# A change to a kernel

A Trainium2 kernel in raw Bass. Each change is traced through the code before it is run; then its result is given, and at the end why.

## The inputs

From the reference program:

~~~python
kernel_name = 'mk_gps_d1_gnn_r8_853ba5'
~~~

The reference program's inputs, by name, type and shape:

~~~text
x: float32 [12500, 256]
src: int32 [200000]
dst: int32 [200000]
L0_gnn_w1: float32 [256, 256]
L0_gnn_b1: float32 [256]
L0_gnn_gamma: float32 [256]
L0_gnn_beta: float32 [256]
L0_gnn_w2: float32 [256, 256]
L0_gnn_b2: float32 [256]
L0_gnn_w_gcn: float32 [256, 256]
L0_gnn_b_gcn: float32 [256]
L0_mix_wq: float32 [256, 256]
L0_mix_bq: float32 [256]
L0_mix_wk: float32 [256, 256]
L0_mix_bk: float32 [256]
L0_mix_wv: float32 [256, 256]
L0_mix_bv: float32 [256]
L0_mix_wo: float32 [256, 256]
L0_mix_bo: float32 [256]
L0_ffn_W_gat: float32 [256, 16]
L0_ffn_att_src: float32 [4, 4]
L0_ffn_att_dst: float32 [4, 4]
L0_ffn_b_gat: float32 [16]
L0_ffn_ln_gamma: float32 [16]
L0_ffn_ln_beta: float32 [16]
L0_ffn_W1: float32 [4, 256, 512]
L0_ffn_b1: float32 [4, 512]
L0_ffn_W2: float32 [4, 512, 256]
L0_ffn_b2: float32 [4, 256]
L0_ffn_edge_index: int32 [2, 131072]
~~~

## The kernel

This version passes the check below. Parts that the changes do not touch are left out, as marked.

~~~python
from contextlib import ExitStack, nullcontext
import concourse.bass as bass
from concourse import mybir
F32 = mybir.dt.float32
I32 = mybir.dt.int32
U32 = mybir.dt.uint32
U16 = mybir.dt.uint16
BF16 = mybir.dt.bfloat16
ALU = mybir.AluOpType
ACT = mybir.ActivationFunctionType
AX = mybir.AxisListType
N = 12500
D = 256
P = 128
TN = 125
NT = N // TN
SUB = 4
BN = SUB * TN
NB = N // BN
# ... lines 20 to 26 left out
HALVES = 2
ROUND = BATCH * HALVES
def steps_for(edges, unit):
    most = (edges + NT * P * unit) // P
    return -(-most // ROUND) * ROUND
UNIT_GCN = 1
S_GCN = steps_for(E_GCN, UNIT_GCN)
G_GCN = -(-S_GCN // P)
NE, FF = 4, 512
MC = FF // P
GH = 4
BIG = 1e30
# ... lines 39 to 44 stand in the diff
LIST = P * GC
LOW, TOP = 10, 17
EARLY = 21
HEAD = 2
def blocks(eng, body):
    with eng.Fori(0, NB // 2) as i:
        body(i * 2, i, 0)
        body(i * 2 + 1, i, 1)
    if NB % 2:
        body(NB - 1, NB // 2, 0)
class Mem:
    def __init__(self, nc, ctx):
        self.nc, self.ctx, self.sems, self.kept = nc, ctx, [], []
        ctx.callback(self.clear)
    def clear(self):
        if not self.sems + self.kept:
            return
        with self.nc.Block() as block:
            @block.gpsimd
            def _(pool):
                for s in self.sems + self.kept:
# ... lines 66 to 68 left out
    def sb(self, name, shape, dt=F32):
        return self.ctx.enter_context(self.nc.sbuf_tensor(name, shape, dt))
    def ps(self, name, shape, dt=F32):
        return self.ctx.enter_context(self.nc.psum_tensor(name, shape, dt))
    def sem(self, name):
        self.sems.append(self.nc.alloc_semaphore(name))
        return self.sems[-1]
    def gather_sem(self, name):
        self.kept.append(self.nc.alloc_semaphore(name))
        return self.kept[-1]
    def dram(self, name, shape, dt=F32):
        return self.nc.dram_tensor(name, shape, dt).ap()
def constants(nc, m, K):
    K.ident = m.sb("ident", [P, P])
    K.ones = m.sb("ones", [P, P])
    K.before = m.sb("before", [P, P])
    K.iota = m.sb("iota", [P, P])
    K.iota_h = m.sb("iota_h", [P, P], BF16)
    K.head = m.sb("head", [P, P])
    K.part = m.sb("part", [P, 1])
# ... lines 89 to 120 left out
def rows_in_two(sp, out, src, sem):
    for p0, p1 in ((0, 120), (120, TN)):
        sp.dma_start(out[p0:p1], src[p0:p1]).then_inc(sem, 16)
def places(nc, K, tag, n_part, cols, tile_h, cnt_all, base, place, unsorted=None):
    with ExitStack() as ctx:
# ... lines 126 to 135 left out
        counted, summed, chain, placed, marked, ranked, kept = (m.sem(tag + x) for x in (
            "_counted", "_summed", "_chain", "_placed", "_marked", "_ranked", "_kept"))
        q = slice(0, n_part)
        with nc.Block() as block:
            @block.vector
            def _(dve):
                with where(dve, unsorted):
# ... lines 143 to 164 left out
                    def keep(t, e, r):
                        dve.wait_ge(ranked, t + 1)
                        dve.wait_ge(kept, t + 1)
                        dve.sem_inc(passed, 1)
                        dve.copy_predicated(place_f[q], eq[q, e], run[q, r]).then_inc(kept, 1)
                    dve.sem_inc(kept, 1)
# ... lines 171 to 173 left out
                    with dve.Fori(0, (NT - 4) // 6) as i:
                        for j in range(6):
                            t = i * 6 + j
                            dve.wait_ge(kept, t + 1)
                            mark(t + 2, (j + 2) % 3)
                            sum_up(t + 1, (j + 1) % 3, (j + 1) % 2)
                            keep(t, j % 3, j % 2)
                    for t in range((NT - 4) // 6 * 6, NT):
                        dve.wait_ge(kept, t + 1)
# ... lines 183 to 186 left out
                        keep(t, t % 3, t % 2)
                    dve.wait_ge(kept, NT + 1)
# ... lines 189 to 199 left out
class Scatter:
# ... lines 201 to 206 left out
    def run(self, pool, first, rounds):
        q = self.q
        def one(i, h):
            c = (i + first) * (BATCH * HALVES) + h * BATCH
# ... lines 211 to 235 left out
    K.unsorted = m.sb("unsorted", [1, 1], I32)
    K.gcn_pay = m.sb("gcn_pay", [P, GCN_C, 2], I32)
    K.gcn_tile = m.sb("gcn_tile", [P, GCN_C], BF16)
    K.gcn_node = m.sb("gcn_node", [P, GCN_C], BF16)
# ... lines 240 to 245 left out
        after = m.sb("after", [P, 1], I32)
# ... lines 247 to 301 left out
def first_half(nc, K, A):
# ... lines 303 to 306 left out
    with ExitStack() as ctx:
# ... lines 308 to 311 left out
        b1c = m.sb("b1c", [P, KC])
        b2c = m.sb("b2c", [P, KC])
        b2r = m.sb("b2r", [P, KC, P])
        on = K.so_x[:, 0, 0:TN * HB].bitcast(BF16).rearrange("p (s n b) -> p s n b", s=2, b=HB)
        ot = K.so_x[:, 1, 0:NT * HB].bitcast(BF16).rearrange("p (s b n) -> p s b n", s=2, b=HB)
        number = K.so_own[:, 0:TN * HB // 2].bitcast(BF16).rearrange("p (n b) -> p n b", b=HB)
        xin = m.sb("a_xin", [P, 3, SUB, D])
        xn = m.sb("a_xn", [P, 2, SUB, D])
        xnT = m.sb("a_xnT", [P, 2, KC, BN])
        st6 = m.sb("a_st6", [P, 2, SUB, 6])
        mv = m.sb("a_mv", [P, 2, SUB, 2])
        rs = m.sb("a_rs", [P, 2, SUB, 2])
# ... lines 324 to 338 stand in the diff
        def hT(k):
            return K.acc[:].rearrange("p (k j) f -> p k (j f)", j=SUB)[:, k, 0:KC * BN].rearrange("p (c n) -> p c n", c=KC)
        with nc.Block() as block:
            @block.sync
            def _(sp):
                def load(k):
                    if k >= 3:
                        sp.wait_ge(xn_s, (k - 2) * SUB)
                    rows_in_two(sp, xin[:, k % 3], A.x[k * BN:(k + 1) * BN].rearrange("(j p) f -> p j f", p=TN), x_in[k % 3])
                load(0)
                for t, a in ((w1T, A.w1T), (w2, A.w2), (wgT, A.wgT)):
                    sp.dma_start(t[:], a.rearrange("(c p) o -> p c o", p=P)).then_inc(w_s, 16)
                with nc.allow_non_contiguous_dma(reason="biases"):
                    for t, a in ((b1c, A.b1), (b2c, A.b2)):
# ... lines 353 to 358 stand in the diff
                    sp.wait_ge(xnT_s, (k + 1) * KC)
# ... lines 360 to 365 stand in the diff
                    pe.wait_ge(node_s, r + 1)
                    pe.wait_ge(tile_s, r + 1)
                    for b in range(HB):
                        mm = pe.matmul(pdeg[0:NT, 0, q], ot[0:c, r % 2, b], on[0:c, r % 2, :, b], start=r == 0 and b == 0,
                                       stop=r == rounds - 1 and b == HB - 1)
                    mm.then_inc(used, 1)
                def turn(k):
                    pe.wait_ge(xn_s, (k + 1) * SUB)
                    if k:
                        pe.wait_ge(xnT_s, k * KC)
                    for ch in range(KC):
                        for j in range(SUB):
# ... lines 378 to 407 left out
                pe.wait_ge(deg_s, 1)
                pe.transpose(pdeg[q, 1, 0:NT], by_tile[0:NT], K.ident[0:NT, 0:NT]).then_inc(both_s, 1)
                pe.wait_ge(deg_s, 3)
                pe.matmul(pb[:, D:D + NT], K.ones[q], K.degree[q], start=True, stop=True).then_inc(both_s, 1)
            @block.scalar
            def _(act):
# ... lines 414 to 418 left out
                for k in range(NB):
# ... lines 420 to 427 left out
                    for o in range(KC):
                        act.wait_ge(h_s, k * KC + o + 1)
                        act.activation(hT(k)[:, o], ph[:, o, 0:BN], ACT.Identity, bias=b1c[:, o:o + 1]).then_inc(hT_s, 1)
                act.wait_ge(deg_s, 2)
                act.activation(deg[q], deg[q], ACT.Sqrt).then_inc(root_s, 1)
            @block.vector
            def _(dve):
                def onehot(r):
# ... lines 436 to 438 left out
                    dve.tensor_tensor(on[0:c, r % 2], number[0:c], K.gcn_node[0:c, cols].unsqueeze(1).to_broadcast([c, TN, HB]),
                                      ALU.is_equal).then_inc(node_s, 1)
                    wide = [c, HB, NT]
                    dve.tensor_tensor(ot[0:c, r % 2], K.iota_h[0:c, 0:NT].unsqueeze(1).to_broadcast(wide),
                                      K.gcn_tile[0:c, cols].unsqueeze(2).to_broadcast(wide), ALU.is_equal).then_inc(tile_s, 1)
# ... lines 444 to 453 left out
                def normalise(k):
                    s = k % 2
                    dve.wait_ge(root_s, k + 1)
                    dve.reciprocal(rs[q, s, :, 0], rs[q, s, :, 1]).then_inc(rec_s, 1)
                    dve.wait_ge(rec_s, k + 1)
                    if k >= 2:
                        dve.wait_ge(turned, (k - 1) * KC)
                    for j in range(SUB):
                        dve.tensor_scalar(xn[q, s, j], xin[q, k % 3, j], mv[q, s, j, 0:1], rs[q, s, j, 0:1],
                                          ALU.subtract, ALU.mult).then_inc(xn_s, 1)
                def of_h(k):
# ... lines 465 to 470 stand in the diff
                statistics(0)
                normalise(0)
                for k in range(NB):
                    if k:
                        onehot(k * each)
                    if k + 1 < NB:
                        statistics(k + 1)
                    onehot(k * each + 1)
                    if k + 1 < NB:
                        normalise(k + 1)
                    onehot(k * each + 2)
# ... lines 482 to 488 left out
                dve.tensor_copy(by_tile[0:NT], pdeg[0:NT, 0, q]).then_inc(deg_s, 1)
                of_h(NB - 1)
                dve.wait_ge(both_s, 3)
                dve.tensor_scalar(deg[q], pdeg[q, 1, 0:NT], 1.0, None, ALU.add).then_inc(deg_s, 1)
                dve.tensor_copy(K.degree[q], pdeg[q, 1, 0:NT]).then_inc(deg_s, 1)
                dve.wait_ge(stat_s, NB * KC)
# ... lines 495 to 499 left out
                dve.reciprocal(K.dinv[q], deg[q]).then_inc(v, 1)
# ... lines 501 to 504 left out
def table_rows(nc, K, A):
    with ExitStack() as ctx:
# ... lines 507 to 517 left out
        G = G_GCN
# ... lines 519 to 529 left out
        first = m.sb("t_first", [P, G])
# ... lines 531 to 539 left out
        def hT(k):
            return K.acc[:].rearrange("p (k j) f -> p k (j f)", j=SUB)[:, k, 0:KC * BN].rearrange("p (c n) -> p c n", c=KC)
        with nc.Block() as block:
            @block.sync
            def _(sp):
# ... lines 545 to 547 left out
                for k in range(NB):
# ... lines 549 to 556 left out
                    rows_in_two(sp, K.table[k * BN:(k + 1) * BN].rearrange("(j p) f -> p j f", p=TN),
# ... lines 558 to 568 left out
            def _(pe):
# ... lines 570 to 586 left out
                for k in range(NB):
                    product(k)
                    if k in at:
                        turn(at.index(k))
            @block.scalar
            def _(act):
# ... lines 593 to 595 left out
                def relu(k):
                    if k >= 2:
                        act.wait_ge(px_s, (k - 1) * 2)
                    for c in range(KC):
                        act.activation(r[:, k % 2, c], hT(k)[:, c], ACT.Relu, bias=shift[:, c:c + 1],
                                       scale=scale[:, c:c + 1]).then_inc(relu_s, 1)
                def rows(k):
# ... lines 603 to 607 left out
                for k in range(NB):
                    if k + 1 < NB:
                        relu(k + 1)
                    rows(k)
            @block.vector
            def _(dve):
# ... lines 614 to 640 left out
                st = step[:].unsqueeze(2).to_broadcast(both)
                done(dve.tensor_tensor(ended[:], ch_end[:].unsqueeze(1).to_broadcast(both), st, ALU.is_le))
                done(dve.tensor_tensor(mine[:], ch_start[:].unsqueeze(1).to_broadcast(both), st, ALU.is_le))
                done(dve.tensor_tensor(mine[:], mine[:], ended[:], ALU.subtract))
                done(dve.tensor_tensor(mine[:], mine[:], over[:].unsqueeze(1).to_broadcast(both), ALU.mult))
                done(dve.tensor_reduce(first[:], mine[:], AX.X, ALU.add))
                done(dve.scalar_tensor_tensor(first[:], step[:], float(P), first[:], ALU.mult, ALU.add))
# ... lines 648 to 650 left out
                ins = dve.tensor_scalar(first_i[:], first[:], float(E_GCN), None, ALU.min)
# ... lines 652 to 662 left out
                def take(g):
                    dve.wait_ge(turned, g + 1)
                    dve.tensor_copy(K.gcn_srcT[:, g * P:(g + 1) * P], ptr[:, g % 2, 0]).then_inc(used, 1)
                    dve.tensor_copy(K.gcn_dstT[:, g * P:(g + 1) * P], ptr[:, g % 2, 1]).then_inc(used, 1)
                for k in range(NB):
                    for a in range(2):
# ... lines 669 to 672 left out
                        dve.tensor_tensor(tmp[q, k % 2, two], px[q, k % 2, two],
                                          K.b_both[q].unsqueeze(1).to_broadcast([TN, 2, D]), ALU.add).then_inc(tmp_s, 1)
                    if k + 1 in at:
                        split_up(at.index(k + 1))
                    if k - 1 in at:
                        take(at.index(k - 1))
# ... lines 679 to 683 left out
def gather_mix(nc, K, A):
    RING, HB = 4, 16
    with ExitStack() as ctx:
        m = Mem(nc, ctx)
        rows = m.sb("g_rows", [P, RING, 4, D])
# ... lines 689 to 747 left out
        first = m.sb("so_first", [P, 4])
# ... lines 749 to 761 left out
        K.goes, K.opens, K.cut = (flat[:, 4 * HALF - (i + 1) * GC:4 * HALF - i * GC] for i in range(3))
        K.gat_src = own[:, 0:GC].bitcast(U32)
        with nc.Block() as block:
            @block.gpsimd
            def _(pool):
                pool.iota(loops, [[-1, HALF]], base=E_GAT - 1, channel_multiplier=-HALF).then_inc(made, 1)
                pool.iota(odd[:], [[1, 1]], base=0, channel_multiplier=1).then_inc(made, 1)
                for g in range(S_GCN // 4):
                    if g >= RING:
                        pool.wait_ge(mm_s, 2 * (g - RING + 1))
                    for j in range(4):
                        pool.indirect_dma_start(out=rows[:, g % RING, j], out_offset=None, in_=K.table,
# ... lines 774 to 777 left out
            def _(sp):
# ... lines 779 to 782 left out
                sp.dma_start(bv, A.bv.rearrange("(a c o) -> a c o", a=1, c=KC).to_broadcast([P, KC, P])).then_inc(w_s, 16)
# ... lines 784 to 788 left out
                def load(k):
                    if k >= 2:
                        sp.wait_ge(kv_s, (k - 1) * SUB)
                    sp.dma_start(xnT[:, k % 2], K.xnT_d[k]).then_inc(in_n[k % 2], 16)
                def load2(k):
# ... lines 794 to 798 left out
                    rows_in_two(sp, xo[:, k % 2], A.x[k * BN:(k + 1) * BN].rearrange("(j p) f -> p j f", p=TN), in_x[k % 2])
                load(0)
                load(1)
                for k in range(NB):
                    sp.wait_ge(qf_s, (k + 1) * KC)
                    sp.dma_start(K.qT_d[k], qf[:, k % 2]).then_inc(out_q[k % 2], 16)
                    if k + 2 < NB:
                        load(k + 2)
# ... lines 807 to 811 left out
                for k in range(NB):
# ... lines 813 to 820 left out
                    rows_in_two(sp, K.pre_d[k], xo[:, k % 2], out_x[k % 2])
# ... lines 822 to 827 left out
            def _(pe):
                def gathered(p):
                    g, j = divmod(p, 2)
# ... lines 831 to 835 left out
                    for b in range(2):
                        mm = pe.matmul(ps[q, p % 4, b], hot[:, g % 4, 2 * j + b], rows[:, g % RING, 2 * j + b],
# ... lines 838 to 912 left out
                def degrees(i):
                    r, b0 = divmod(4 * i, HB)
# ... lines 915 to 965 left out
                for p in range(SLOTS):
                    gathered(p)
                    k, r = divmod(p - MIX1, W1)
# ... lines 969 to 976 left out
                    k, r = divmod(p - MIX2, W2)
# ... lines 978 to 989 left out
            def _(act):
# ... lines 991 to 1065 left out
                for p in range(SLOTS):
                    k, r = divmod(p - MIX1, W1)
# ... lines 1068 to 1072 left out
                    k, r = divmod(p - MIX2, W2)
# ... lines 1074 to 1078 left out
            def _(dve):
                def build(g):
# ... lines 1081 to 1083 left out
                    dve.tensor_tensor(hot[:, g % 4], K.iota[:, q].unsqueeze(1).to_broadcast(shape),
                                      K.gcn_dstT[:, 4 * g:4 * g + 4].unsqueeze(2).to_broadcast(shape), ALU.is_equal
# ... lines 1086 to 1106 left out
                def middle(i):
# ... lines 1108 to 1114 left out
                    if i == 2:
# ... lines 1116 to 1121 left out
                        dve.tensor_tensor(zc[:], mask[:], kvs[:, :, P:P + 1].to_broadcast([P, KC, 8]), ALU.mult).then_inc(mid_s, 1)
# ... lines 1123 to 1152 left out
                def degrees(i):
                    r, at = divmod(i, W3)
# ... lines 1155 to 1159 left out
                    if at == 0:
                        dve.tensor_tensor(on[:, r % 2], number, node_h[:, cols].unsqueeze(1).to_broadcast([P, TN, HB]),
                                          ALU.is_equal).then_inc(node_s, 1)
                    else:
                        wide = [P, HB, NT]
                        dve.tensor_tensor(ot[:, r % 2], K.iota_h[:, 0:NT].unsqueeze(1).to_broadcast(wide),
                                          tile_h[:, cols].unsqueeze(2).to_broadcast(wide), ALU.is_equal).then_inc(tile_s, 1)
                def numbers(i):
# ... lines 1168 to 1174 left out
                    if i == 2:
                        dve.tensor_copy(number[:], K.iota_h[:, q].unsqueeze(2).to_broadcast([P, TN, HB])).then_inc(id_s, 1)
                        dve.wait_ge(id_s, 4)
                def sorter():
# ... lines 1179 to 1196 left out
                    step(dve.tensor_scalar(o16[:, :, 0], loops, float(N - 1), None, ALU.min), wait=False)
# ... lines 1198 to 1260 left out
                def lists():
# ... lines 1262 to 1279 left out
                    then(dve.tensor_reduce(first[:, 0:1], col, AX.X, ALU.min))
                    yield
                    then(dve.tensor_scalar(K.whole[:], first[:, 0:1], float(GC), -BIG, ALU.is_lt, ALU.mult))
                    then(dve.tensor_scalar(first[:, 0:1], first[:, 0:1], float(GC), None, ALU.min))
                    then(dve.scalar_tensor_tensor(first[:, 1:2], K.part[:], float(GC), first[:, 0:1], ALU.mult, ALU.add))
                    then(dve.tensor_scalar(first[:, 2:3], K.part[:], float(1 - GC), float(LIST + 1), ALU.mult, ALU.add))
                    then(dve.tensor_scalar(first[:, 3:4], first[:, 0:1], 0.5, None, ALU.is_lt))
                    then(dve.tensor_tensor(first[:, 2:3], first[:, 2:3], first[:, 3:4], ALU.mult))
                    then(dve.scalar_tensor_tensor(K.gat_head[:, 1:2], first[:, 1:2], -1.0, first[:, 2:3], ALU.add, ALU.add))
# ... lines 1289 to 1300 left out
                for p in range(SLOTS):
# ... lines 1302 to 1306 left out
                    k, r = divmod(p - MIX1, W1)
# ... lines 1308 to 1313 left out
                    k, r = divmod(p - MIX2, W2)
# ... lines 1315 to 1342 left out
def second_norm(nc, K, A):
    with ExitStack() as ctx:
# ... lines 1345 to 1356 left out
        trow = m.sb("c_trow", [P, NT, TROW])
        ptr = m.ps("c_ptr", [P, 2, KC, 512])
        ph = m.ps("c_ph", [P, 2, 512])
        S = {n: m.sem("c_" + n) for n in (
            "w", "x1", "st", "mv", "eps", "root", "rec", "xf", "turned", "xfT", "h", "h_sb", "prod", "row", "trow", "out", "pass")}
# ... lines 1362 to 1364 left out
        with nc.Block() as block:
            @block.sync
            def _(sp):
                sp.dma_start(wg[:], A.W_gat.rearrange("(c p) o -> p c o", p=P)).then_inc(S["w"], 16)
                for n, a in enumerate((A.att_src, A.att_dst)):
                    sp.dma_start(att[:, n], a.rearrange("(o h) e -> o (h e)", o=1).to_broadcast([P, GW])
                                 ).then_inc(S["w"], 16)
                def load(k, i, s):
                    sp.wait_ge(S["x1"], k * SUB + SUB)
                    for p0, p1 in ((0, 120), (120, TN)):
                        sp.dma_start(pre[p0:p1, s], K.pre_d[bass.ds(k, 1)].rearrange("a p j f -> p (a j) f")[p0:p1]
                                     ).then_inc(l_in[s], 16)
# ... lines 1377 to 1383 left out
                                 ).then_inc(xf_s[s], 16)
                load(0, 0, 0)
                load(1, 0, 1)
                with sp.Fori(0, (NB - 3) // 2) as i:
                    for s in range(2):
                        load(i * 2 + 2 + s, i + 1, s)
                        store(i * 2 + s, i, s)
                load(NB - 1, 0, 0)
                store(NB - 3, 0, 0)
                store(NB - 2, 0, 1)
                store(NB - 1, 0, 0)
                for s in range(2):
# ... lines 1396 to 1402 stand in the diff
                dve.sem_inc(S["x1"], 2 * SUB)
                dve.wait_ge(S["w"], 16 * 3)
                def statistics(k, i, s):
                    dve.wait_ge(l_in[s], i * 32 + 32)
                    dve.wait_ge(x1_s[s], i * 32)
                    for j in range(SUB):
                        t = k * SUB + j
                        dve.scalar_tensor_tensor(x1[0:TN, s, j], K.acc[0:TN, bass.ds(t, 1), :].rearrange("p a f -> p (a f)"),
                                                 K.dinv[0:TN, bass.ds(t, 1)], pre[0:TN, s, j], ALU.mult, ALU.add
                                                 ).then_inc(S["x1"], 1)
                    dve.wait_ge(S["x1"], k * SUB + 3 * SUB)
                    for j in range(SUB):
# ... lines 1415 to 1441 left out
                dve.tensor_copy(trow[0:TN, :, 0:GW], hg[0:TN]).then_inc(S["row"], 1)
                for a, out in ((0, trow[0:TN, :, GW:ROW]), (1, trow[0:TN, :, ROW:TROW])):
                    dve.tensor_tensor(prod[0:TN], hg[0:TN], att[0:TN, a].unsqueeze(1).to_broadcast(shape), ALU.mult
# ... lines 1445 to 1448 left out
                dve.sem_inc(S["trow"], 1)
# ... lines 1450 to 1485 left out
class Expert:
# ... lines 1487 to 1490 left out
        self.b2 = m.sb("f_b2", [P, NE, D])
        self.xfT = m.sb("f_xfT", [P, 2, KC, BN])
        self.hh = m.sb("f_hh", [P, 2, MC, BN])
    def up(self, pe, ph, s, e, o):
        for c in range(KC):
            mm = pe.matmul(ph[:, o, 0:BN], self.w1[:, e, c, o * P:(o + 1) * P], self.xfT[:, s, c],
                           start=c == 0, stop=c == KC - 1)
        return mm
    def down(self, pe, py, e, j):
        for c in range(MC):
            mm = pe.matmul(py[0:TN, e % 2, j // 2, (j % 2) * D:(j % 2 + 1) * D], self.hh[:, e % 2, c, j * TN:(j + 1) * TN],
# ... lines 1502 to 1515 stand in the diff
        e_ = m.sb("n_e", [P, GH, W])
        mx = m.sb("n_mx", [P, 2, GH, W + 1])
        wf = m.sb("n_wf", [P, 2, GH, W])
        x = m.sb("n_x", [P, GW, W])
        o_ = m.sb("n_o", [P, 2, W, TROW])
        x1 = m.sb("p_x1", [P, 2, SUB, D])
        xb = m.sb("p_xb", [P, SUB, D])
        ob = m.sb("p_ob", [P, 2, SUB, NE, D])
        ph = m.ps("p_ph", [P, MC, 512])
        py = m.ps("p_py", [P, 2, 2, 512])
        head_s, v, exp_s, max_s, eaten, zeroed = (m.sem("n_" + s) for s in ("head", "v", "exp", "max", "eaten", "zeroed"))
        w_s, up_s, hh_s, down_s, xb_s, ob_s = (m.sem("p_" + s) for s in ("w", "up", "hh", "down", "xb", "ob"))
# ... lines 1528 to 1531 left out
        kept = [m.sem(f"p_kept{s}") for s in range(2)]
        TO_EXP, ALL = 15, 36
        OBS = NE * 2
        with nc.Block() as block:
            @block.gpsimd
            def _(pool):
                pool.indirect_dma_start(out=first[:], out_offset=None, in_=K.gtab,
                                        in_offset=bass.IndirectOffsetOnAxis(ap=K.gat_head[:, 0:1], axis=0)
                                        ).then_inc(head_s, 16)
                for c in range(chunks):
                    if c >= 3:
                        pool.wait_ge(eaten, c - 2)
                    for j in range(W):
                        pool.indirect_dma_start(out=rows[:, c % 3, j], out_offset=None, in_=K.gtab,
                                                in_offset=bass.IndirectOffsetOnAxis(
                                                    ap=K.gat_src[:, c * W + j:c * W + j + 1], axis=0)
                                                ).then_inc(got[c % 3], 16)
            @block.sync
            def _(sp):
                def load(k):
                    s = k % 2
                    if k >= 2:
                        sp.wait_ge(up_s, (k - 1) * NE * MC)
                    sp.dma_start(X.xfT[:, s], K.xfT_d[k].rearrange("p c n -> p c n")).then_inc(in_x[s], 16)
                    if k >= 2:
                        sp.wait_ge(xb_s, (k - 1) * NE)
                    rows_in_two(sp, x1[:, s], K.x1_d[k], in_1[s])
                def keep(c):
                    sp.wait_ge(v, (c + 1) * ALL)
                    sp.wait_ge(max_s, c + 1)
                    sp.dma_start(K.gout[0:LIST].rearrange("(p c) f -> p c f", p=P)[:, c * W:(c + 1) * W], o_[:, c % 2]
                                 ).then_inc(stored[c % 2], 16)
                for e in range(NE):
                    sp.dma_start(X.w1[:, e], A.W1[e].rearrange("(c p) o -> p c o", p=P)).then_inc(w_s, 16)
                    sp.dma_start(X.w2[:, e], A.W2[e].rearrange("(c p) o -> p c o", p=P)).then_inc(w_s, 16)
                    sp.dma_start(X.b2[:, e], A.b2f[e:e + 1].to_broadcast([P, D])).then_inc(w_s, 16)
                    with nc.allow_non_contiguous_dma(reason="biases"):
                        sp.dma_start(X.b1[:, e], A.b1f[e].rearrange("(c p) -> p c", p=P)).then_inc(w_s, 16)
                load(0)
# ... lines 1571 to 1584 stand in the diff
                    sp.wait_ge(kept[s], 32 * ((EARLY + 1 - s) // 2))
                sp.wait_ge(zeroed, 17)
            @block.tensor
            def _(pe):
                pe.wait_ge(w_s, 64 * NE)
                def up(k, e):
                    for o in range(MC):
                        n = k * (NE * MC) + e * MC + o
                        if n >= MC:
                            pe.wait_ge(hh_s, n - MC + 1)
                        X.up(pe, ph, k % 2, e, o).then_inc(up_s, 1)
                def down(k, e):
                    pe.wait_ge(hh_s, k * (NE * MC) + (e + 1) * MC)
                    if k or e >= 2:
                        pe.wait_ge(ob_s, k * OBS + (e - 1) * 2)
                    for j in range(SUB):
                        X.down(pe, py, e, j).then_inc(down_s, 1)
                for k in range(EARLY):
# ... lines 1603 to 1609 left out
            def _(dve):
# ... lines 1611 to 1616 left out
                def to_exponents(c):
                    s, q, span = c % 3, c % 2, slice(c * W, (c + 1) * W)
                    by_col = rows[:, s].rearrange("p w f -> p f w")
                    opens, cut = (t[:, span].unsqueeze(1).to_broadcast([P, GH, W]) for t in (K.opens, K.cut))
                    if c == 0:
                        step(dve.memset(mx[:, q, :, 0:1], -BIG))
                        dve.wait_ge(head_s, 16)
                    else:
                        step(dve.tensor_copy(mx[:, q, :, 0:1], mx[:, 1 - q, :, W:W + 1]))
                    dve.wait_ge(got[s], 16 * W * (c // 3 + 1))
                    step(dve.tensor_tensor(am[:], by_col[:, ROW:TROW], opens, ALU.mult))
                    for h in range(GH):
                        last = first[:, ROW + h:ROW + h + 1] if c == 0 else ad[:, 1 - q, h, W - 1:W]
                        step(dve.tensor_tensor_scan(ad[:, q, h], K.goes[:, span], am[:, h], last, ALU.mult, ALU.add),
                             wait=h == GH - 1)
                    step(dve.tensor_tensor(e_[:], ad[:, q], by_col[:, GW:ROW], ALU.add))
                    step(dve.scalar_tensor_tensor(e_[:], e_[:], 0.2, e_[:], ALU.mult, ALU.max))
                    dve.wait_ge(max_s, max(c - 1, 0))
                    for h in range(GH):
                        step(dve.tensor_tensor_scan(mx[:, q, h, 1:W + 1], K.cut[:, span], e_[:, h], mx[:, q, h, 0:1],
                                                    ALU.add, ALU.max), wait=h == GH - 1)
                    step(dve.tensor_tensor(wf[:, 0], e_[:], mx[:, q, :, 1:W + 1], ALU.subtract), wait=False)
                    step(dve.tensor_tensor(wf[:, 1], mx[:, q, :, 0:W], cut, ALU.add))
                    step(dve.tensor_tensor(wf[:, 1], wf[:, 1], mx[:, q, :, 1:W + 1], ALU.subtract), wait=False)
                    assert n[0] == c * ALL + TO_EXP
                def sums(c):
                    s, q = c % 3, c % 2
                    by_col = rows[:, s].rearrange("p w f -> p f w")
                    dve.wait_ge(exp_s, c + 1)
                    heads = [P, GH, NE, W]
                    step(dve.tensor_tensor(x[:].rearrange("p (h e) w -> p h e w", h=GH),
                                           by_col[:, 0:GW].rearrange("p (h e) w -> p h e w", h=GH),
                                           wf[:, 0].unsqueeze(2).to_broadcast(heads), ALU.mult))
                    dve.sem_inc(eaten, 1)
                    if c >= 2:
                        dve.wait_ge(stored[q], 16 * (c // 2))
                    for g in range(ROW):
                        h = g // NE if g < GW else g - GW
                        step(dve.tensor_tensor_scan(o_[:, q, :, g], wf[:, 1, h], x[:, g] if g < GW else wf[:, 0, h],
                                                    0.0 if c == 0 else o_[:, 1 - q, W - 1, g:g + 1], ALU.mult, ALU.add),
                             wait=g == ROW - 1)
                    assert n[0] == (c + 1) * ALL
                def take(k, e):
                    s = k % 2
                    if e == 0:
                        dve.wait_ge(in_1[s], 32 * (k // 2 + 1))
                        if k >= 2:
                            dve.wait_ge(kept[s], 32 * (k // 2))
                    if k or e:
                        dve.wait_ge(ob_s, k * OBS + e * 2)
                    dve.tensor_tensor(xb[0:TN], x1[0:TN, s], X.b2[0:TN, e].unsqueeze(1).to_broadcast([TN, SUB, D]), ALU.add
                                      ).then_inc(xb_s, 1)
                    dve.wait_ge(xb_s, k * NE + e + 1)
                    for a in range(2):
                        pair = slice(2 * a, 2 * a + 2)
                        dve.wait_ge(down_s, (k * NE + e) * SUB + 2 * a + 2)
                        dve.tensor_tensor(ob[0:TN, s, pair, e], py[0:TN, e % 2, a].rearrange("p (j f) -> p j f", j=2),
# ... lines 1674 to 1687 stand in the diff
                step(dve.tensor_copy(K.tail[:, 0], o_[:, q, W - 1, 0:ROW]))
                step(dve.tensor_copy(K.tail[:, 1, 0:GW].rearrange("p (h e) -> p h e", h=GH),
                                     mx[:, q, :, W:W + 1].to_broadcast([P, GH, NE])))
                step(dve.tensor_copy(K.tail[:, 1, GW:ROW], mx[:, q, :, W]))
                step(dve.tensor_copy(K.tail[:, 2], K.whole[:].to_broadcast([P, ROW])))
            @block.scalar
            def _(act):
                def gelu(k, e):
                    if k or e >= 2:
                        act.wait_ge(down_s, (k * NE + e - 1) * SUB)
                    for o in range(MC):
                        act.wait_ge(up_s, k * (NE * MC) + e * MC + o + 1)
                        act.activation(X.hh[:, e % 2, o], ph[:, o, 0:BN], ACT.Gelu, bias=X.b1[:, e, o:o + 1]).then_inc(hh_s, 1)
                def chunk(c):
                    act.wait_ge(v, c * ALL + TO_EXP)
                    act.activation(wf[:], wf[:], ACT.Exp).then_inc(exp_s, 1)
                    if c >= 2:
                        act.wait_ge(stored[c % 2], 16 * (c // 2))
# ... lines 1706 to 1717 stand in the diff
        m = Mem(nc, ctx)
        ends = m.sb("f_ends", [P, 3, P])
        mx = m.sb("f_mx", [P, P + 1])
        sums = m.sb("f_sums", [P, P + 1])
        wf = m.sb("f_wf", [P, 2, P])
        x = m.sb("f_x", [P, P])
        carry = m.sb("f_carry", [P, 2, ROW])
        row = m.sb("f_row", [P, TROW])
        new = m.sb("f_new", [P, TROW])
        two = m.sb("f_two", [P, 2, GH])
        part = m.sb("f_part", [P, 2, ROW])
# ... lines 1729 to 1733 left out
        with nc.Block() as block:
# ... lines 1735 to 1749 left out
            def _(pe):
# ... lines 1751 to 1754 left out
                pe.transpose(pb[:, 0], sums[r, 0:P], K.ident[r, r])
# ... lines 1756 to 1763 left out
            def _(dve):
# ... lines 1765 to 1771 left out
                step(dve.memset(sums[r, 0:1], 0.0), wait=False)
# ... lines 1773 to 1780 left out
                step(dve.tensor_tensor_scan(sums[r, 1:P + 1], wf[r, 1], x[r], 0.0, ALU.mult, ALU.add), wait=False)
# ... lines 1782 to 1785 left out
                step(dve.tensor_tensor(new[:, ROW:TROW], carry[:, 1, GW:ROW], row[:, ROW:TROW], ALU.max))
                step(dve.tensor_tensor(two[:, 0], carry[:, 1, GW:ROW], new[:, ROW:TROW], ALU.subtract), wait=False)
                step(dve.tensor_tensor(two[:, 1], row[:, ROW:TROW], new[:, ROW:TROW], ALU.subtract), wait=False)
                dve.wait_ge(exp_s, 2)
                for a, t in enumerate((carry[:, 0], row[:, 0:ROW])):
                    step(dve.tensor_tensor(part[:, a, 0:GW].rearrange("p (h e) -> p h e", h=GH),
                                           t[:, 0:GW].rearrange("p (h e) -> p h e", h=GH),
                                           two[:, a].unsqueeze(2).to_broadcast([P, GH, NE]), ALU.mult), wait=False)
# ... lines 1794 to 1796 left out
def finale(nc, K, A):
    late, ready = list(range(EARLY, NB)), list(range(EARLY))
    parts = len(late) * NE
    ahead = [HEAD + (EARLY - HEAD) * (n + 1) // parts for n in range(parts)]
    order = [("ready", i) for i in range(HEAD if parts else EARLY)]
# ... lines 1802 to 1804 left out
    RING = 3
    with ExitStack() as ctx:
# ... lines 1807 to 1816 left out
        ob = m.sb("z_ob", [P, RING, SUB, NE, D])
# ... lines 1818 to 1820 left out
        py = m.ps("z_py", [P, 2, 2, 512])
# ... lines 1822 to 1831 left out
        with nc.Block() as block:
            @block.sync
            def _(sp):
                def out_rows(k):
                    return A.out[k * BN:(k + 1) * BN].rearrange("(j p) f -> p j f", p=TN)
                def load_late(i):
# ... lines 1838 to 1843 left out
                    rows_in_two(sp, y[:, s], K.x1_d[late[i]], in_y[s])
                def load_early(i):
# ... lines 1846 to 1848 left out
                    rows_in_two(sp, ob[:, s], K.o_d[ready[i]], in_o[s])
                def store_late(i):
                    sp.wait_ge(y_s, (i + 1) * NY)
                    rows_in_two(sp, out_rows(late[i]), y[:, i % 2], out_y[i % 2])
                def store_early(i):
                    sp.wait_ge(sum_s, (i + 1) * NO)
                    rows_in_two(sp, out_rows(ready[i]), part[:, i % RING], out_o[i % RING])
                for n, a in enumerate((A.b_gat, A.ln_gamma, A.ln_beta)):
                    sp.dma_start(row[:, n], a.rearrange("(a o) -> a o", a=1).to_broadcast([P, GW])).then_inc(row_s, 16)
# ... lines 1858 to 1899 left out
            def _(act):
                def gelu(i, e):
                    n = i * NE + e
                    if n >= 2:
                        act.wait_ge(down_s, (n - 1) * SUB)
                    for o in range(MC):
                        act.wait_ge(up_s, n * MC + o + 1)
                        act.activation(X.hh[:, e % 2, o], ph[:, o, 0:BN], ACT.Gelu, bias=X.b1[:, e, o:o + 1]).then_inc(hh_s, 1)
                def first_part(i):
# ... lines 1909 to 1912 left out
                    for j in range(SUB):
                        t = ready[i] * SUB + j
                        act.activation(part[q, s, j], ob[q, s, j, 0], ACT.Copy, scale=K.gate[q, t, 0:1]).then_inc(part_s, 1)
# ... lines 1916 to 1919 left out
                for n in range(min(2, parts)):
                    gelu(0, n)
                act.wait_ge(gated, 1)
                for kind, i in order:
                    if kind == "ready":
                        first_part(i)
                    elif 2 <= i + 1 < parts:
                        gelu((i + 1) // NE, (i + 1) % NE)
            @block.vector
            def _(dve):
# ... lines 1930 to 1934 left out
                def wide(ap, width=GW):
                    return ap.unsqueeze(2).to_broadcast([TN, NT, width])
                def param(r):
                    return row[q, r].unsqueeze(1).to_broadcast([TN, NT, GW])
# ... lines 1939 to 1941 left out
                step(dve.tensor_tensor(agg[q].rearrange("p t (h e) -> p t h e", h=GH),
                                       K.gsum[q, :, 0:GW].rearrange("p t (h e) -> p t h e", h=GH),
                                       den[q].unsqueeze(3).to_broadcast([TN, NT, GH, NE]), ALU.mult))
# ... lines 1945 to 1959 left out
                for e in range(NE):
                    first = True
                    for f in range(NE):
                        if f == e:
                            continue
                        out = rank[q, :, e] if first else cmp_[q]
                        step(dve.tensor_tensor(out, sc[q, :, f], sc[q, :, e], ALU.is_ge if f < e else ALU.is_gt))
                        if not first:
                            step(dve.tensor_tensor(rank[q, :, e], rank[q, :, e], cmp_[q], ALU.add))
                        first = False
# ... lines 1970 to 1995 left out
                def weigh_early(i):
                    s = i % RING
                    dve.wait_ge(part_s, (i + 1) * SUB)
                    for e in range(1, NE):
                        for j in range(SUB):
# ... lines 2001 to 2003 left out
                            dve.scalar_tensor_tensor(part[q, s, j], ob[q, s, j, e], g, part[q, s, j], ALU.mult, ALU.add
# ... lines 2005 to 2008 left out
                    else:
                        weigh_late(i // NE, i % NE)
def program(nc, A):
    with ExitStack() as ctx:
        m = Mem(nc, ctx)
        class K:
            pass
        K.gcn_pairs = m.dram("gcn_pairs", [E_GCN + P, 2], I32)
        K.xnT_d = m.dram("xnT_d", [NB, P, KC, BN])
        K.qT_d = m.dram("qT_d", [NB, P, KC, BN])
        K.xfT_d = m.dram("xfT_d", [NB, P, KC, BN])
# ... lines 2020 to 2026 stand in the diff
        K.gcn_td = m.dram("gcn_td", [G_GCN * P], I32)
        constants(nc, m, K)
        K.dinv = m.sb("dinv", [P, NT])
        K.gat_last = m.sb("gat_last", [P, NT], U32)
        K.gat_head = m.sb("gat_head", [P, 2], U32)
        K.whole = m.sb("gat_whole", [P, 1])
        K.so_x = m.sb("so_x", [P, 2, 2 * HALF])
        K.so_own = m.sb("so_own", [P, GC])
        with ExitStack() as c1:
            m1 = Mem(nc, c1)
            K.gcn_srcT = m1.sb("gcn_srcT", [P, G_GCN * P], U32)
# ... lines 2038 to 2059 left out
        K.gsum = m.sb("gsum", [P, NT, TROW])
        K.expert = Expert(m)
# ... lines 2062 to 2066 left out
        K.gate = m.sb("gate", [P, NT, NE])
# ... lines 2068 to 2078 left out
def kernel(**inputs):
# ... lines 2080 to 2092 left out
    A.out = nc.dram_tensor("out_x", (N, D), _mybir.dt.float32, kind="ExternalOutput").ap()
# ... lines 2094 to 2096 left out
~~~

## The check

Each version is built for the chip and then run in the instruction-level simulator with its race detector on. The run must end, and the outputs must be finite and agree with the reference within bounds. A version can fail by a data race, a semaphore race, a deadlock, NaN or inf, wrong values, a read of memory that it has not written, or a refusal by the build. The simulator fills memory that was never written with NaN and refuses most reads of bytes that still belong to an earlier tile.

## Change 1, to the kernel above

~~~diff
--- before.py
+++ after.py
@@ -39,6 +39,7 @@
 GW = GH * NE
 ROW = GW + GH
 TROW = ROW + GH
+TWIDE = 128
 SELF = 1 << 14
 HALF = E_GAT // P
 GC = -(-(E_GAT + N) // P)
@@ -324,15 +325,16 @@
         stats = m.sb("a_stats", [P, KC, NB, 6])
         by_tile = m.sb("a_by_tile", [P, TN])
         deg = m.sb("a_deg", [P, NT])
+        blank = m.sb("a_blank", [P, TWIDE - TROW])
         pdeg = m.ps("a_pdeg", [P, 2, P])
         ptr = m.ps("a_ptr", [P, KC, 512])
         ph = m.ps("a_ph", [P, KC, 512])
         pw = m.ps("a_pw", [P, 512])
         pb = m.ps("a_pb", [P, 512])
         (w_s, both_s, numbered, node_s, tile_s, used, st_s, mv_s, eps_s, root_s, rec_s, xn_s, turned, xnT_s, h_s, hT_s,
-         stat_s, deg_s, v) = (m.sem("a_" + s) for s in (
+         stat_s, deg_s, v, blank_s) = (m.sem("a_" + s) for s in (
              "w", "both", "numbered", "node", "tile", "used", "st", "mv", "eps", "root", "rec", "xn", "turned", "xnT",
-             "h", "hT", "stat", "deg", "v"))
+             "h", "hT", "stat", "deg", "v", "blank"))
         x_in = [m.sem(f"a_x_in{s}") for s in range(3)]
         stored = [m.sem(f"a_stored{s}") for s in range(2)]
         q = slice(0, TN)
@@ -353,6 +355,9 @@
                         sp.dma_start(t[:], a.rearrange("(c p) -> p c", p=P)).then_inc(w_s, 16)
                 load(1)
                 load(2)
+                sp.wait_ge(blank_s, 1)
+                sp.dma_start(K.gtab.rearrange("(t p) f -> p t f", p=TN)[:, :, TROW:TWIDE],
+                             blank[q].unsqueeze(1).to_broadcast([TN, NT, TWIDE - TROW])).then_inc(blank_s, 16)
                 for k in range(NB):
                     if k + 3 < NB:
                         load(k + 3)
@@ -360,6 +365,7 @@
                     sp.dma_start(K.xnT_d[k], xnT[:, k % 2]).then_inc(stored[k % 2], 16)
                 for s in range(2):
                     sp.wait_ge(stored[s], 16 * ((NB + 1 - s) // 2))
+                sp.wait_ge(blank_s, 17)
             @block.tensor
             def _(pe):
                 def degrees(r):
@@ -465,6 +471,7 @@
                     for o in range(KC):
                         dve.wait_ge(hT_s, k * KC + o + 1)
                         dve.bn_stats(stats[:, o, k], hT(k)[:, o]).then_inc(stat_s, 1)
+                dve.memset(blank[:], 0.0).then_inc(blank_s, 1)
                 dve.tensor_copy(number, K.iota_h[:, 0:TN].unsqueeze(2).to_broadcast([P, TN, HB])).then_inc(numbered, 1)
                 dve.wait_ge(numbered, 1)
                 onehot(0)
@@ -1396,7 +1403,7 @@
                     sp.wait_ge(x1_s[s], 32 * ((NB + 1 - s) // 2))
                     sp.wait_ge(xf_s[s], 16 * ((NB + 1 - s) // 2))
                 sp.wait_ge(S["trow"], 1)
-                sp.dma_start(K.gtab.rearrange("(t p) f -> p t f", p=TN), trow[0:TN]).then_inc(S["out"], 16)
+                sp.dma_start(K.gtab.rearrange("(t p) f -> p t f", p=TN)[:, :, 0:TROW], trow[0:TN]).then_inc(S["out"], 16)
                 sp.wait_ge(S["out"], 16)
             @block.vector
             def _(dve):
@@ -1502,14 +1509,15 @@
                            self.w2[:, e, c], start=c == 0, stop=c == MC - 1, skip_group_check=True)
         return mm
 def gat_experts(nc, K, A):
-    W = 102
+    W = 34
     chunks = GC // W
-    at_block = [3, 5, 8, 10, 12, 15, 17, 19]
+    units = EARLY * NE
+    at_unit = [4 + 31 * c // 10 for c in range(chunks) if 5 + 31 * c // 10 < units]
     with ExitStack() as ctx:
         m = Mem(nc, ctx)
         X = K.expert
-        rows = m.sb("n_rows", [P, 3, W, TROW])
-        first = m.sb("n_first", [P, TROW])
+        rows = m.sb("n_rows", [P, 3, W, TWIDE])
+        first = m.sb("n_first", [P, TWIDE])
         zero = m.sb("n_zero", [P, TROW])
         am = m.sb("n_am", [P, GH, W])
         ad = m.sb("n_ad", [P, 2, GH, W])
@@ -1571,14 +1579,16 @@
                 load(1)
                 sp.wait_ge(zeroed, 1)
                 sp.dma_start(K.gout[LIST:LIST + P], zero[:]).then_inc(zeroed, 16)
-                for k in range(EARLY):
-                    if k + 2 < EARLY:
-                        load(k + 2)
-                    sp.wait_ge(ob_s, (k + 1) * OBS)
-                    rows_in_two(sp, K.o_d[k], ob[:, k % 2], kept[k % 2])
-                    if k in at_block:
-                        keep(at_block.index(k))
-                for c in range(len(at_block), chunks):
+                for u in range(units):
+                    if u - 1 in at_unit:
+                        keep(at_unit.index(u - 1))
+                    k, e = divmod(u, NE)
+                    if e == NE - 1:
+                        if k + 2 < EARLY:
+                            load(k + 2)
+                        sp.wait_ge(ob_s, (k + 1) * OBS)
+                        rows_in_two(sp, K.o_d[k], ob[:, k % 2], kept[k % 2])
+                for c in range(len(at_unit), chunks):
                     keep(c)
                 for s in range(2):
                     sp.wait_ge(stored[s], 16 * ((chunks + 1 - s) // 2))
@@ -1674,14 +1684,13 @@
                                           xb[0:TN, pair], ALU.add).then_inc(ob_s, 1)
                 dve.memset(zero[:], 0.0).then_inc(zeroed, 1)
                 dve.wait_ge(w_s, 64 * NE)
-                for k in range(EARLY):
-                    for e in range(NE):
-                        take(k, e)
-                        if k in at_block and e == 0:
-                            to_exponents(at_block.index(k))
-                        if k in at_block and e == 2:
-                            sums(at_block.index(k))
-                for c in range(len(at_block), chunks):
+                for u in range(units):
+                    take(*divmod(u, NE))
+                    if u - 1 in at_unit:
+                        sums(at_unit.index(u - 1))
+                    if u in at_unit:
+                        to_exponents(at_unit.index(u))
+                for c in range(len(at_unit), chunks):
                     to_exponents(c)
                     sums(c)
                 q = (chunks - 1) % 2
@@ -1706,12 +1715,11 @@
                     act.copy(o_[:, c % 2, :, ROW:TROW].rearrange("p w h -> p h w"), mx[:, c % 2, :, 1:W + 1]
                              ).then_inc(max_s, 1)
                 act.wait_ge(w_s, 64 * NE)
-                for k in range(EARLY):
-                    for e in range(NE):
-                        gelu(k, e)
-                        if k in at_block and e == 1:
-                            chunk(at_block.index(k))
-                for c in range(len(at_block), chunks):
+                for u in range(units):
+                    gelu(*divmod(u, NE))
+                    if u - 1 in at_unit:
+                        chunk(at_unit.index(u - 1))
+                for c in range(len(at_unit), chunks):
                     chunk(c)
 def gat_finish(nc, K):
     with ExitStack() as ctx:
@@ -2020,7 +2028,7 @@
         K.pre_d = m.dram("pre_d", [NB, TN, SUB, D])
         K.x1_d = m.dram("x1_d", [NB, TN, SUB, D])
         K.table = m.dram("table", [N, D])
-        K.gtab = m.dram("gtab", [N, TROW])
+        K.gtab = m.dram("gtab", [N, TWIDE])
         K.gout = m.dram("gout", [LIST + P, TROW])
         K.o_d = m.dram("o_d", [EARLY, TN, SUB, NE, D])
         K.list_d = m.dram("list_d", [2 * E_GAT])
~~~

### Trace

1. Hunks in order.
 - `TWIDE = 128` is added; TROW = 16+4+4 = 24.
 - first_half gets `blank` [128, 104] and the semaphore `blank_s`. A memset on vector and a DMA on sync fill `K.gtab` columns 24:128, and sync waits for 17 at the end.
 - second_norm stores `trow` to columns 0:24 of gtab.
 - gat_experts: W goes from 102 to 34, `at_block` becomes `at_unit`, and `rows` and `first` become 128 wide. The sync, vector and scalar loops now run over units u = 4k+e.
 - `gtab` becomes [N, TWIDE].

2. The tuple of names in first_half. The left side ends `stat_s, deg_s, v, blank_s` and has 20 names. The strings run from "w" to "blank", also 20, in the same positions. The unpacking holds.

3. The fill of gtab. Vector runs `dve.memset(blank[:], 0.0).then_inc(blank_s, 1)` as the first instruction after its definitions, with no printed wait before it. Sync has `sp.wait_ge(blank_s, 1)`, then the DMA that adds 16, then `sp.wait_ge(blank_s, 17)`. Can the wait for 1 be met by the DMA? It is issued behind that wait, so only the memset can meet it. The value 17 needs all 16 DMA increments, which the Trainium skill's DMA page gives as the only sign that all data has landed. Neither semaphore race nor early release of `blank` remains.

4. Shapes of that DMA. The destination is gtab viewed as (t p) f -> p t f, giving [125, 100, 104]. The source is `blank[q]` [125, 104], unsqueezed and broadcast to [125, 100, 104]. A repeated source is allowed, and each destination element is named once. There are 12500 runs of 416 B. The slowest dim is 125, so k = 5 and each engine gets about 2500 descriptors, far below 65,535. The last dim is contiguous on both sides. Could this sync wait stall the loads? load(0), load(1) and load(2) are already issued, and the memset depends on none of them.

5. The store in second_norm writes `[:, :, 0:TROW]` from `trow[0:TN]`, [125, 100, 24] on both sides. Its columns are disjoint from the fill, and the fill was waited for in an earlier block. Together 0:24 and 24:128 cover all 12500 rows, so a gather of 128 floats reads no unwritten byte for any index below N.

6. Other readers of gtab. The printed readers are the gathers into `first[:]` [128, 128] and `rows[:, c % 3, j]` [128, 128]. Both match the new row. gat_finish has `row` [P, TROW], but its gather lines are left out. Its columns ROW:TROW are combined by max as a running maximum, which is what `gout` holds, and `K.gat_head[:, 1:2]` is built from part*GC, a list position. `gout` keeps width TROW. The printed lines show no narrow reader of gtab.

7. Space in gat_experts, bytes per partition. `rows` was 3*102*24*4 = 29376 and is 3*34*128*4 = 52224, +22848. `first` adds 416. The W-sized tiles am, ad, e_, mx, wf, x and o_ were 1632+3264+1632+3296+3264+6528+19584 = 39200 and are 544+1088+544+1120+1088+2176+6528 = 13088, -26112. The net is -2848. In first_half the growth is 416; the total cannot be formed from the printed lines.

8. Chunk cover. `chunks = GC // W`. The passing code stores columns c*102.. only and takes the tail from column W-1 of the last chunk, so right values need GC to be a multiple of 102. It is then a multiple of 34 too, and the chunk count triples. E_GAT is left out. Slices of `K.goes`, `K.opens`, `K.cut` and `gat_src` end at GC. The carries `ad[:, 1-q, h, W-1:W]`, `mx[..., W:W+1]` and `o_[:, 1-q, W-1, g]` follow W by name.

9. Placement. 4 + 31*c//10 parses as 4 + (31c)//10: 4, 7, 10, 13, ..., 31, 35. The spacing is 3 or 4, so the units u in the list and u-1 in the list never coincide, and sums(c) always comes before to_exponents(c+1). The filter keeps 5+... < 84, so the largest at is 82 (c = 25), and its u = 83 is still inside the loop. The filter is a prefix, so `range(len(at_unit), chunks)` continues properly on all three engines.

10. Step counts. to_exponents makes 1+1+4+2+4+3 = 15 = TO_EXP. sums makes 1+20 = 21, total 36 = ALL. Neither depends on W, and both asserts hold.

11. Deadlock, first chunk, at = 4. Vector runs take(4), then to_exponents(0), so v reaches 15. Scalar runs gelu(5), then chunk(0), which waits for v >= 15. Does take(4) need anything after chunk(0)? It needs down(4), whose hh comes from gelu(4), already past. Vector then runs take(5), which needs hh of gelu(5), issued before chunk(0); then sums(0) waits for exp_s >= 1. Sync at u = 5 runs keep(0), waiting for v >= 36 and max_s >= 1. Lines of the tensor loop are left out. If it runs up one unit ahead, up(6) needs only gelu(5), also before chunk(0).

12. A middle chunk, c = 10, at = 35. chunk(10) at unit 36 waits for stored[0] >= 80, which is keep(8) at unit 4+24+1 = 29. Before it, in the unit loop, sync has only waits for units up to 29: keep(0..7), stores of blocks up to 6 and loads of blocks up to 8. None needs chunk(10). sums(10) waits for the same 80. The other direction: can keep hold up a load that vector or tensor needs? At u = 35 sync issues load(10), while block 9 was loaded at u = 31. up(36) and take(36) use block 9, so a keep at u = 35 or 36 waits on nothing that needs load(10). In general block k+1 is loaded at u = 4k-1, one whole block ahead.

13. The last trips. At u = 83, k = 20, no load is issued; sync stores o_d[20] after ob_s >= 168 = 84*2. `kept` then gets 32 per store as before. stored[s] ends at 16*((chunks+1-s)//2), one increment per keep.

14. Buffer reuse. gathers into slot c%3 wait for eaten >= c-2, and sums(c-3) increments it after its waited read of `rows`. got[c%3] grows by 16*34 = 544 per chunk and the wait `16 * W * (c // 3 + 1)` follows. No later gather on that semaphore starts before the slot is eaten, so the full count is unambiguous. mx[q] columns 1: are rewritten after max_s >= c-1, i.e. after the scalar copy of c-2. o_[q] is rewritten by both engines after stored. wf is rewritten after sums(c-1), whose last step waits. The take between the unwaited last wf step and sums is harmless, since sums waits for exp_s and scalar waits for v.

15. Operands. The views of `rows` differ in the w stride, 128 instead of 24 elements, and in the w count, 34 instead of 102; the number of dims and the partition starts are unchanged, and all are fp32 in SBUF on vector. The scans take [128, 34] inputs with an equal output shape.

16. Weighing. No fault was met. The riskiest new access is the gather of full 128-wide gtab rows, whose columns 24:128 would be NaN if unfilled; the fill DMA with `sp.wait_ge(blank_s, 17)` closes it. Residual doubt lies in the left-out gat_finish gather, the exact tensor loop and the first_half space total. The forecast is that the version passes.

Verdict before the run: it passes the check (chance of passing: 88 in 100).

### Result

The version passed the check. It also gave the right result on a Trainium2 chip.

## Why change 1 passed

A near version produced NaN or inf:

~~~text
NonfiniteError: gtab has 13312 nan elements, 81.25% of the runs that the gather moves
~~~

From that version to this one:

~~~diff
--- before.py
+++ after.py
@@ -326,4 +326,5 @@
         by_tile = m.sb("a_by_tile", [P, TN])
         deg = m.sb("a_deg", [P, NT])
+        blank = m.sb("a_blank", [P, TWIDE - TROW])
         pdeg = m.ps("a_pdeg", [P, 2, P])
         ptr = m.ps("a_ptr", [P, KC, 512])
@@ -332,7 +333,7 @@
         pb = m.ps("a_pb", [P, 512])
         (w_s, both_s, numbered, node_s, tile_s, used, st_s, mv_s, eps_s, root_s, rec_s, xn_s, turned, xnT_s, h_s, hT_s,
-         stat_s, deg_s, v) = (m.sem("a_" + s) for s in (
+         stat_s, deg_s, v, blank_s) = (m.sem("a_" + s) for s in (
              "w", "both", "numbered", "node", "tile", "used", "st", "mv", "eps", "root", "rec", "xn", "turned", "xnT",
-             "h", "hT", "stat", "deg", "v"))
+             "h", "hT", "stat", "deg", "v", "blank"))
         x_in = [m.sem(f"a_x_in{s}") for s in range(3)]
         stored = [m.sem(f"a_stored{s}") for s in range(2)]
@@ -355,4 +356,7 @@
                 load(1)
                 load(2)
+                sp.wait_ge(blank_s, 1)
+                sp.dma_start(K.gtab.rearrange("(t p) f -> p t f", p=TN)[:, :, TROW:TWIDE],
+                             blank[q].unsqueeze(1).to_broadcast([TN, NT, TWIDE - TROW])).then_inc(blank_s, 16)
                 for k in range(NB):
                     if k + 3 < NB:
@@ -362,4 +366,5 @@
                 for s in range(2):
                     sp.wait_ge(stored[s], 16 * ((NB + 1 - s) // 2))
+                sp.wait_ge(blank_s, 17)
             @block.tensor
             def _(pe):
@@ -467,4 +472,5 @@
                         dve.wait_ge(hT_s, k * KC + o + 1)
                         dve.bn_stats(stats[:, o, k], hT(k)[:, o]).then_inc(stat_s, 1)
+                dve.memset(blank[:], 0.0).then_inc(blank_s, 1)
                 dve.tensor_copy(number, K.iota_h[:, 0:TN].unsqueeze(2).to_broadcast([P, TN, HB])).then_inc(numbered, 1)
                 dve.wait_ge(numbered, 1)
~~~

The easiest place to break was columns 24 to 127 of the widened table. `K.gtab` becomes `[N, TWIDE]`, yet second_norm writes only `[:, :, 0:TROW]`, while each gather in gat_experts moves all 128 floats of a row.

What keeps it right is the fill in first_half: a DMA from `blank` over `[:, :, TROW:TWIDE]` of all 12500 rows. `sp.wait_ge(blank_s, 1)` holds it until the memset is done. `sp.wait_ge(blank_s, 17)` holds the block's end until all 16 DMA increments are in. The skill page on DMA says only the full 16 means that all data has landed.

The near version lacks exactly the tile, the semaphore `blank_s`, the memset, the fill and its waits. Its message counts 13312 NaN elements, which is 128 rows times 104 columns, and 104/128 is 81.25%. So one gather of 128 rows found every pad column unwritten. The vector code reads only columns below `TROW`, so the pad was refused because it was moved.

The deciding rule comes from the message and the check: NaN in the runs that a gather moves is an error, even where no later instruction reads it. A chip run of the near version: not run. The printed lines never use the pad values.

The trace in hindsight. The forecast was right. Steps 3 to 5, named again in step 16, decided it: the pad columns are filled, and that fill is waited for before any gather.

Step 9 is false where it says "the largest at is 82 (c = 25), and its u = 83". 31*25 is 775, so the value is 4 + 77 = 81 and the follow-up unit is 82. c = 26 would give 84, which the filter drops (5 + 80 = 85). The conclusion holds.

Step 6 (gat_finish's gather), step 8 (`E_GAT`) and step 11 (the tensor loop) rested on left-out lines. The pass settles these and the first_half space total for this build.

To carry over. When a DRAM row is padded so that a gather moves more bytes, check that every added column is written, and its DMA waited for in full, before the first gather, even if no compute instruction reads those columns.
